# A change to a kernel

A Trainium2 kernel in raw Bass. Each change is traced through the code before it is run; then its result is given, and at the end why.

## The inputs

From the reference program:

~~~python
kernel_name = 'mk_conv_preact_d2_conv_nchw256_r2_909901'
_drawn_inputs = setup_inputs
def setup_inputs(seed: int=0):
    np.random.seed(seed)
    _w = jnp.asarray
    def _rec_inputs():
        import jax
        import jax.numpy as jnp
        _gk = jax.random.key(seed)
        x = -0.000125 + 0.9999 * jax.random.normal(jax.random.fold_in(_gk, 1), (2, 128, 128, 128), jnp.float32)
        return x
    x = _rec_inputs()
    def _L0_conv_setup():
        import jax, jax.numpy as jnp
        import numpy as np
        DIM = 128
        NUM_HEADS = 16
        WS = 8
        key = jax.random.key(seed)
        ks = jax.random.split(key, 6)
        B, C, H, W = (2, DIM, 128, 128)
        std = 1.0 / np.sqrt(C)
        x = jax.random.normal(ks[0], (B, C, H, W), dtype=jnp.float32)
        ac_w = jax.random.normal(ks[1], (C,), dtype=jnp.float32) * std
        ac_b = jax.random.normal(ks[2], (C,), dtype=jnp.float32) * 0.01
        qkv_w = jax.random.normal(ks[3], (3 * C, C), dtype=jnp.float32) * std
        proj_w = jax.random.normal(ks[4], (C, C), dtype=jnp.float32) * std
        proj_b = jax.random.normal(ks[5], (C,), dtype=jnp.float32) * 0.01
        return {'x': x, 'ac_w': ac_w, 'ac_b': ac_b, 'qkv_w': qkv_w, 'proj_w': proj_w, 'proj_b': proj_b}
    _L0_conv_all = _L0_conv_setup()
    _L0_conv_in = {k: v for k, v in _L0_conv_all.items() if k in ('ac_w', 'ac_b', 'qkv_w', 'proj_w', 'proj_b')}
    del _L0_conv_all
    def _L1_conv_setup():
        import jax, jax.numpy as jnp
        import numpy as np
        key = jax.random.key(seed)
        k1, k2, k3 = jax.random.split(key, 3)
        B, C, H, Wd = (16, 128, 56, 56)
        inp = jax.random.normal(k1, (B, C, H, Wd), dtype=jnp.float32)
        W = jax.random.normal(k2, (C, C, 3, 3), dtype=jnp.float32) / np.sqrt(C * 9)
        bias = jax.random.uniform(k3, (C, 1, 1), dtype=jnp.float32)
        return {'inp': inp, 'W': W, 'bias': bias}
    _L1_conv_all = _L1_conv_setup()
    _L1_conv_in = {k: v for k, v in _L1_conv_all.items() if k in ('W', 'bias')}
    del _L1_conv_all
    return {'x': x, 'L0_conv_ac_w': _L0_conv_in['ac_w'], 'L0_conv_ac_b': _L0_conv_in['ac_b'], 'L0_conv_qkv_w': _L0_conv_in['qkv_w'], 'L0_conv_proj_w': _L0_conv_in['proj_w'], 'L0_conv_proj_b': _L0_conv_in['proj_b'], 'L1_conv_W': _L1_conv_in['W'], 'L1_conv_bias': _L1_conv_in['bias']}
def setup_inputs(seed=0):
    import zlib
    import numpy as np
    out = dict(_drawn_inputs(seed))
    spreads = {}
    factors = {'L0_conv_ac_b': 40.345, 'L0_conv_proj_b': 5.661}
    for name, (base, spread) in spreads.items():
        noise = np.random.default_rng([zlib.crc32(name.encode()), seed]).standard_normal(out[name].shape)
        drawn = base * np.exp(spread * noise) if base else spread * noise
        out[name] = jnp.asarray(drawn.astype(out[name].dtype))
    for name, factor in factors.items():
        out[name] = (out[name] * factor).astype(out[name].dtype)
    return out
~~~

## The kernel

This version passes the check below. Parts that the changes do not touch are left out, as marked.

~~~python
from contextlib import ExitStack
import concourse.bass as bass
from concourse import mybir
F32 = mybir.dt.float32
F16 = mybir.dt.float16
ALU = mybir.AluOpType
ACT = mybir.ActivationFunctionType
AX = mybir.AxisListType
P = 128
BATCH = 2
C = 128
SIDE = 128
PIX = SIDE * SIDE
HEADS, HD, WS = 16, 8, 8
WIN = WS * WS
GROUPS, GC = 32, 4
EPS = 1e-5
UW = 8
UT = UW * WIN
# ... lines 20 to 33 stand in the diff
CONV_SCALE = 256.0
TINY = 1e-12
# ... lines 36 to 41 left out
ROW_TAPS = 3
MATS = PLANES * ROW_TAPS
LOADS = 8
# ... lines 45 to 58 stand in the diff
        w_hi = sb("w_hi", [P, 3, P], F16)
        w_lo = sb("w_lo", [P, 3, P], F16)
        pw = sb("pw", [P, P])
        c_hi = sb("c_hi", [P, MATS, P], F16)
        c_lo = sb("c_lo", [P, MATS, P], F16)
        ident = sb("ident", [P, P])
        share = sb("share", [P, P])
        vecs = sb("vecs", [P, 4])
        st = sb("st", [P, UNITS, 6])
        sc = sb("sc", [P, 24])
# ... lines 69 to 75 stand in the diff
            return work[:, at:at + n]
        aff = part(0, 512)
        gpre = part(512, 512)
        g32 = part(1024, 512)
        qk = part(1536, 1024).bitcast(F16).rearrange("p (s t) -> p s t", s=4)
        probs = part(2560, 2 * 1024).rearrange("p (s t) -> p s t", s=2)
        rec = [part(4608 + 32 * h, 32).rearrange("p (a e) -> p a e", e=2) for h in range(2)]
        o_n = [part(4672 + 256 * h, 256) for h in range(2)]
        o_t = part(5184, 512)
# ... lines 85 to 92 left out
        raw_proj = part(384, 128)
        raw_conv = part(640, C * TAPS).rearrange("p (i k) -> p i k", k=TAPS)
        mixed = part(1792, 2 * ROW_TAPS * C).rearrange("p (m k i) -> p m k i", m=2, k=ROW_TAPS)
        outer = part(2560, ROW_TAPS * C).rearrange("p (k i) -> p k i", k=ROW_TAPS)
        middle = part(2944, ROW_TAPS * C).rearrange("p (k i) -> p k i", k=ROW_TAPS)
        ones = work[0:2, 3328:3328 + P]
        ps = ctx.enter_context(nc.psum_tensor("ps", [P, 8, 512], F32))
# ... lines 100 to 106 stand in the diff
            names[name] = (s, per)
            return s
        aff_done = sem("aff_done"); gpre_done = sem("gpre_done"); g32_done = sem("g32_done")
        g_hi_done = sem("g_hi_done"); g_lo_done = sem("g_lo_done")
        q_done = sem("q_done"); k_done = sem("k_done"); v_done = sem("v_done")
        q_hi_done = sem("q_hi_done"); q_lo_done = sem("q_lo_done")
# ... lines 113 to 125 stand in the diff
        x_hi_done = sem("x_hi_done", PLANES); x_lo_done = sem("x_lo_done", PLANES)
        conv_done = sem("conv_done", PLANES); m0_out = sem("m0_out"); m1_out = sem("m1_out"); m2_out = sem("m2_out", 2)
        m3_out = sem("m3_out"); cadd_done = sem("cadd_done")
        out_done = sem("out_done", 16); next_in = sem("next_in", 16); nbn_done = sem("nbn_done")
        settled = sem("settled")
        w_in = sem("w_in"); x_in = [sem(f"x_in{i}") for i in range(LOADS)]; kept_done = sem("kept_done")
        pool_set = sem("pool_set"); pe_step = sem("pe_step"); act_step = sem("act_step")
        dve_step = sem("dve_step"); coef_ready = sem("coef_ready"); pads_zero = sem("pads_zero")
        aggr_done = sem("aggr_done"); gmean_done = sem("gmean_done"); dev_done = sem("dev_done")
        gvar_done = sem("gvar_done"); var_done = sem("var_done"); root_done = sem("root_done")
        amax_done = sem("amax_done"); diag_done = sem("diag_done"); scaled_done = sem("scaled_done")
# ... lines 137 to 139 left out
        def after(eng, s, unit, k=None):
            name = next(n for n, (h, _) in names.items() if h is s)
            per = names[name][1]
            eng.wait_ge(s, unit * per + (AHEAD * per + (per if k is None else k)))
            if eng is nc.sync:
                settle(eng)
        def settle(eng):
            eng.sem_inc(settled, 1)
        def pixels(u):
            return (u // ACROSS) * WS, (u % ACROSS) * UCOL
        block = ctx.enter_context(nc.Block())
        def iterations(eng, b, one, late=None):
# ... lines 152 to 167 stand in the diff
            with eng.Fori(0, (CUNITS - 4) // 2) as t:
                one(t * 2 + 2, 0, False, False)
                one(t * 2 + 3, 1, False, False)
            for t in range(CUNITS - 2, CUNITS):
                one(t, t % 2, False, t == CUNITS - 1)
        def peeled(i, k):
            return isinstance(i, int) and i == k
        def before_last(t):
            return 1 if peeled(t, CUNITS - 2) else 0
        def column(buf, s):
            return buf[:, :, s:s + SIDE - 1:2]
        def outputs(buf, s):
# ... lines 180 to 192 stand in the diff
            sp.dma_start(vecs[:, 3:4], conv_b.rearrange("c a b -> c (a b)")).then_inc(w_in, 16)
# ... lines 194 to 235 stand in the diff
                    after(sp, cadd_done, n)
                    after(sp, out_done, n - 1)
                    sp.dma_start(out[b, :, bass.ds(t * CROWS, CROWS), :], c_out[par][:, :, :]).then_inc(out_done, 16)
                def conv_one(t, par, top, bottom):
                    n = t + b * CUNITS
                    def refill(s, event):
                        sp.dma_start(img[:, bass.ds(s * CROWS, CROWS), :],
                                     x[b + 1, :, bass.ds(s * CROWS, CROWS), :]).then_inc(event, 16)
                    if b + 1 < BATCH and peeled(t, CUNITS - 2):
                        after(sp, cx_done, n + 1)
                        sp.wait_ge(kept_done, 2)
# ... lines 247 to 256 left out
                conv_units(sp, b, conv_one)
            after(sp, out_done, BATCH * CUNITS - 1)
        @block.gpsimd
        def _(pool):
            g = nc.gpsimd
            g.memset(ident[:, :], 0.0).then_inc(pool_set, 1)
            pool.wait_ge(pool_set, 1)
            g.memset(share[:, :], 1.0 / GC).then_inc(pool_set, 1)
# ... lines 265 to 308 stand in the diff
                        after(pool, res_done, n - 2)
                        g.tensor_tensor(here, here, res.rearrange("p (r c) -> p r c", r=WS), ALU.add).then_inc(x1_done, 1)
                def last_unit():
                    residual(CUNITS - 1, b * CUNITS - 1, 1, kept[1])
                iterations(pool, b, one, late=last_unit if b else None)
# ... lines 314 to 348 left out
        def _(act):
# ... lines 350 to 357 left out
            a.copy(w_hi[:, :, :], ps[:, 0, 0:3 * P].rearrange("p (t d) -> p t d", t=3)).then_inc(act_step, 1)
            act.wait_ge(pe_step, 4)
            a.copy(pw[:, :], ps[:, 1, 0:P]).then_inc(act_step, 1)
# ... lines 361 to 370 stand in the diff
                def one(i, m, on):
                    n = i + b * UNITS
                    def exps(d, p):
                        after(act, st_done, d, p + 1)
# ... lines 375 to 388 stand in the diff
                        after(act, q_done, n + 2)
                        after(act, q_sent, n + 1)
                        a.copy(qk[:, 1, :], ps[:, GA, :]).then_inc(q_hi_done, 1)
                    if "R" in on:
                        after(act, proj_done, n - 2)
                        after(act, x1_done, n - 3)
# ... lines 395 to 414 stand in the diff
                        row, col = pixels(i + 4)
                        if peeled(i, -4):
                            act.wait_ge(coef_ready, 2 * b + 1)
                            after(act, x_lo_done, b * CUNITS - 1)
# ... lines 419 to 437 stand in the diff
                    after(act, conv_done, n, 2)
                    after(act, out_done, n - 2)
                    a.activation(outputs(c_out[par], 1), ps[:, PLANES * par + 1, :], ACT.Identity,
                                 scale=ws[:, R_CONV:R_CONV + 1], bias=vecs[:, 3:4]).then_inc(m1_out, 1)
                def conv_one(t, par, top, bottom):
                    n = t + b * CUNITS
                    def normed(t, n, r0, r1):
                        after(act, even_planes, n - 1)
                        after(act, odd_planes, n - 1)
                        a.activation(cx[:, r0:r1, 1:1 + SIDE], img[:, bass.ds(t * CROWS - 1 + r0, r1 - r0), :],
                                     ACT.Identity, scale=cf[:, C_SLOPE:C_SLOPE + 1], bias=cf[:, C_OFF:C_OFF + 1]).then_inc(cx_done, 1)
                    def high(i, n):
                        after(act, (even_planes, odd_planes)[i % 2], n, i // 2 + 1)
                        after(act, conv_done, n - 1, i + 1)
                        a.copy(x_hi[:, i, :, :], plane[i]).then_inc(x_hi_done, 1)
# ... lines 453 to 469 left out
        def _(dve):
            v = nc.vector
            chain = [0]
            def link(ins):
# ... lines 474 to 485 stand in the diff
            link(v.reciprocal(ws[:, 6:8], am[:, 6:8]))
            for col, src, f in ((S_QKV, ws[:, 6:7], QKV_SCALE), (S_CONV, ws[:, 7:8], CONV_SCALE),
                                (R_QKV, am[:, 6:7], 1.0 / QKV_SCALE), (R_CONV, am[:, 7:8], 1.0 / CONV_SCALE)):
                link(v.tensor_scalar(ws[:, col:col + 1], src, f, None, ALU.mult))
            link(v.tensor_scalar(ws[:, 5:6], ws[:, R_QKV:R_QKV + 1], HD ** -0.5, None, ALU.mult))
# ... lines 491 to 502 left out
            for i in range(UNITS):
                if i % 4 == 0 and i <= 12:
                    if i == 0:
                        hi, lo, src = w_hi[:, :, :], w_lo[:, :, :], ps[:, 0, 0:3 * P]
                        dve.wait_ge(act_step, 1)
                    else:
                        j = i // 4 - 1
                        hi, lo, src = c_hi[:, 4 * j:4 * j + 4, :], c_lo[:, 4 * j:4 * j + 4, :], ps[:, 2 + j, :]
                        dve.wait_ge(act_step, 3 + j)
                    link(v.tensor_tensor(lo, src.rearrange("p (t d) -> p t d", d=P), hi, ALU.subtract))
                dve.wait_ge(x_in[i * LOADS // UNITS], 16)
                stats = v.bn_stats(st[:, i, :], flat[:, i * UT:(i + 1) * UT])
            link(stats)
            def norm(k):
# ... lines 517 to 526 left out
                v.tensor_scalar(gv, ps[:, NORM, 1:2], EPS, None, ALU.add).then_inc(var_done, 1)
# ... lines 528 to 535 left out
            for b in range(BATCH):
# ... lines 537 to 544 left out
                def one(i, m, on):
                    n = i + b * UNITS
                    def divide(d, h):
                        bank = ps[:, PV_B + h, 0:2 * HP * VC].rearrange("p (a c) -> p a c", c=VC)
                        after(dve, pv_done, d, 2 * h + 2)
                        v.reciprocal(rec[h], bank[:, :, 2 * HD:VC]).then_inc(rec_done, 1)
                        after(dve, rec_done, d, h + 1)
                        after(dve, ot_done, d - 1, h + 1)
                        v.tensor_tensor(o_n[h].rearrange("p (a e d) -> p a e d", e=2, d=HD),
                                        bank[:, :, 0:2 * HD].rearrange("p a (e d) -> p a e d", e=2),
                                        rec[h].unsqueeze(3).broadcast_to([P, 2 * HP, 2, HD]), ALU.mult).then_inc(o_done, 1)
                    def row_max(p):
# ... lines 557 to 564 stand in the diff
                    if "D" in on:
                        after(dve, m_hi_done, n)
                        v.scalar_tensor_tensor(out=m_pair[:, 1, :], in0=ps[0:PAIRS * HEADS, M_B, 0:P], scalar=1.0 / PAIR_MAX,
                                               in1=m_pair[:, 0, :], op0=ALU.mult, op1=ALU.subtract).then_inc(m_lo_done, 1)
# ... lines 569 to 584 stand in the diff
                    if "R" in on:
                        row, col = pixels(i - 2)
# ... lines 587 to 589 left out
                    if "C" in on:
                        row_max(3)
                    if "G" in on:
# ... lines 593 to 595 left out
                        v.scalar_tensor_tensor(out=gpre.rearrange("p (r c) -> p r c", r=WS),
# ... lines 597 to 599 left out
                                               op0=ALU.subtract, op1=ALU.mult).then_inc(gpre_done, 1)
# ... lines 601 to 618 left out
                def outputs_of(n, par, steps=(0, 1, 2, 3)):
                    for step in steps:
                        m, to, old, col, event = sums_of[step]
                        after(dve, (m1_out, m0_out, m0_out, m2_out)[step], n)
                        after(dve, conv_done, n, m + 1)
                        v.scalar_tensor_tensor(out=outputs(c_out[par], to), in0=ps[:, PLANES * par + m, :],
                                               scalar=ws[:, col:col + 1], in1=outputs(c_out[par], old),
                                               op0=ALU.mult, op1=ALU.add).then_inc(event, 1)
                def conv_one(t, par, top, bottom):
                    n = t + b * CUNITS
                    def even_plane(k, t, n):
# ... lines 630 to 637 left out
                        v.tensor_tensor(plane[2 * k], column(cx, a), column(cx, c), ALU.subtract).then_inc(even_planes, 1)
                    def low(i, n):
                        after(dve, x_hi_done, n, i + 1)
                        v.tensor_tensor(x_lo[:, i, :, :], plane[i], x_hi[:, i, :, :], ALU.subtract).then_inc(x_lo_done, 1)
# ... lines 642 to 681 left out
                if b + 1 < BATCH:
                    after(dve, nbn_done, CUNITS - 1)
# ... lines 684 to 690 stand in the diff
            t_.matmul(ps[:, 0, 0:2], ones[:, :], am[0:2, 4:6], start=True, stop=True).then_inc(pe_step, 1)
            pe.wait_ge(scaled_done, 1)
            for k in range(3):
                mm = t_.transpose(ps[:, 0, k * P:(k + 1) * P], raw_qkv[:, k, :], ident[:, :])
            mm.then_inc(pe_step, 1)
            mm = t_.transpose(ps[:, 1, 0:P], raw_proj, ident[:, :])
            mm.then_inc(pe_step, 1)
            pe.wait_ge(scaled_done, 2)
            for q in range(MATS):
                i, k = divmod(q, ROW_TAPS)
                src = mixed[:, i - 1, k, :] if i in (1, 2) else raw_conv[:, :, 3 * k + (0 if i == 0 else 2)]
                mm = t_.transpose(ps[:, 2 + q // 4, (q % 4) * P:(q % 4 + 1) * P], src, ident[:, :])
                if q % 4 == 3:
                    mm.then_inc(pe_step, 1)
            def norm_mean(k):
                pe.wait_ge(aggr_done, k + 1)
                t_.matmul(ps[:, NORM, 0:1], share[:, :], sc[:, 0:1], start=True, stop=True).then_inc(gmean_done, 1)
            def norm_variance(k):
                pe.wait_ge(dev_done, k + 1)
                t_.matmul(ps[:, NORM, 1:2], share[:, :], sc[:, 3:4], start=True, stop=True).then_inc(gvar_done, 1)
            def three(o, lhs_hi, lhs_lo, rhs_hi, rhs_lo, first=True, last=True):
                t_.matmul(o, lhs_hi, rhs_hi, start=first, stop=False)
                t_.matmul(o, lhs_lo, rhs_hi, start=False, stop=False)
                return t_.matmul(o, lhs_hi, rhs_lo, start=False, stop=last)
            norm_mean(0)
            norm_variance(0)
            for b in range(BATCH):
# ... lines 718 to 757 stand in the diff
                        after(pe, exp_done, d, p + 1)
                        if p == 0:
                            after(pe, v_out, d)
                        if p % 2 == 0:
                            after(pe, o_done, d - 1, p // 2 + 1)
                        if p == 2 and "D" in on:
                            after(pe, m_lo_done, d + 1)
# ... lines 765 to 773 stand in the diff
                        after(pe, o_done, d, h + 1)
                        for a in range(2):
                            mm = t_.transpose(ps[:, GA, h * 256 + a * P:h * 256 + a * P + P], o_n[h][:, a * P:a * P + P],
                                              ident[:, :])
                        mm.then_inc(ot_done, 1)
# ... lines 779 to 839 stand in the diff
                norm_variance(2 * b + 1)
                def conv_one(t, par, top, bottom):
                    n = t + b * CUNITS
                    for i in range(PLANES):
# ... lines 844 to 846 left out
                        for k in range(ROW_TAPS):
                            q = i * ROW_TAPS + k
                            mm = three(ps[:, bank, :], c_hi[:, q, :], c_lo[:, q, :],
                                       x_hi[:, i, k:k + CROWS, :], x_lo[:, i, k:k + CROWS, :],
                                       first=(k == 0), last=(k == ROW_TAPS - 1))
                        mm.then_inc(conv_done, 1)
# ... lines 853 to 876 left out
~~~

## The check

Each version is built for the chip and then run in the instruction-level simulator with its race detector on. The run must end, and the outputs must be finite and agree with the reference within bounds. A version can fail by a data race, a semaphore race, a deadlock, NaN or inf, wrong values, a read of memory that it has not written, or a refusal by the build. The simulator fills memory that was never written with NaN and refuses most reads of bytes that still belong to an earlier tile.

## Change 1, to the kernel above

~~~diff
--- before.py
+++ after.py
@@ -20,14 +20,16 @@
 UCOL = UW * WS
 ACROSS = SIDE // UCOL
 UNITS = PIX // UT
-HG, HJ = 4, 4
+HR, HG, HJ = 2, 4, 2
 PAIRS = UW // 2
 PARTS = 3
 ROWS = HJ * HD * PARTS
-MROWS = 2 * HJ
+HROWS = HD * PARTS
 HP = HEADS // 2
 VC = 2 * HD + 2
 BUFS = 3
+TWO = 2
+TURN = 6
 G_MAX = 6.0
 PAIR_MAX = 4096.0
 QKV_SCALE = PAIR_MAX / (G_MAX * C)
@@ -45,14 +47,15 @@
 AHEAD = 4
 def build(nc, x, ac_w, ac_b, qkv_w, proj_w, proj_b, conv_w, conv_b, out):
     stackd = nc.dram_tensor("stack_scratch", [BUFS, 2, P, PARTS, UT], F16, kind="Internal").ap()
-    maxd = nc.dram_tensor("max_scratch", [BUFS, PAIRS * HEADS, 2, P], F16, kind="Internal").ap()
     ctx = ExitStack()
     with ctx:
         def sb(name, shape, dt=F32):
             return ctx.enter_context(nc.sbuf_tensor(name, shape, dt))
         img = sb("img", [P, SIDE, SIDE])
-        q_stack = sb("q_stack", [P, BUFS, HG, UT], F16)
-        k_stack = sb("k_stack", [P, BUFS, HG, HJ, UT], F16)
+        q_pl = sb("q_pl", [P, TWO, HG, UT], F16)
+        k_bd = sb("k_bd", [P, TWO, HG, HJ, UT], F16)
+        k_pl = sb("k_pl", [P, TWO, HG, UT], F16)
+        q_bd = sb("q_bd", [P, TWO, HG, HJ, UT], F16)
         v_ext = sb("v_ext", [P, BUFS, UW, HP, VC])
         g_hi = sb("g_hi", [P, BUFS, UT], F16)
         g_lo = sb("g_lo", [P, BUFS, UT], F16)
@@ -69,7 +72,7 @@
         cf = sb("cf", [P, 12])
         am = sb("am", [P, 8])
         ws = sb("ws", [P, 8])
-        m_all = sb("m_all", [P, 2, HG, PAIRS, HJ])
+        m_all = sb("m_all", [P, 2, HEADS, PAIRS])
         m_pair = sb("m_pair", [PAIRS * HEADS, 2, P], F16)
         work = sb("work", [P, 8468])
         def part(at, n):
@@ -100,7 +103,6 @@
         S_B, ST_B, PV_B, GA, GB = 0, 2, 4, 6, 7
         M_B = PV_B + 1
         NORM = 0
-        mask4 = sb("mask4", [P, HJ])
         names = {}
         def sem(name, per=1):
             s = ctx.enter_context(nc.semaphore(name))
@@ -113,13 +115,14 @@
         k_hi_done = sem("k_hi_done"); k_lo_done = sem("k_lo_done")
         v_out = sem("v_out", 2)
         q_sent = sem("q_sent", 32); k_sent = sem("k_sent", 32)
-        q_in = sem("q_in", 16); k_in = sem("k_in", 64)
+        qc_in = sem("qc_in", 32); kc_in = sem("kc_in", 64)
+        qd_in = sem("qd_in", 64); kd_in = sem("kd_in", 32)
         s_done = sem("s_done", 4); max_done = sem("max_done", 4)
         mt_done = sem("mt_done"); m_hi_done = sem("m_hi_done"); m_lo_done = sem("m_lo_done")
-        m_sent = sem("m_sent", 16); m_in = sem("m_in", 16)
+        m_in = sem("m_in", 64)
         st_done = sem("st_done", 4); exp_done = sem("exp_done", 4); pv_done = sem("pv_done", 4)
         rec_done = sem("rec_done", 2); o_done = sem("o_done", 2)
-        ot_done = sem("ot_done", 2); ot_out = sem("ot_out", 2)
+        ot_done = sem("ot_done", 2); ot_out = sem("ot_out")
         proj_done = sem("proj_done"); res_done = sem("res_done"); x1_done = sem("x1_done")
         bn_done = sem("bn_done")
         cx_done = sem("cx_done"); even_planes = sem("even_planes", 2); odd_planes = sem("odd_planes", 2)
@@ -152,16 +155,16 @@
             def active(i):
                 return {s for s, lead in (("G", 4), ("H", 3), ("B", 2), ("C", 1), ("D", 0), ("E", -1), ("R", -2))
                         if 0 <= i + lead < UNITS}
-            first, turns = 2, (UNITS - 6) // BUFS
+            first, turns = 2, (UNITS - 6) // TURN
             for i in range(-4, first):
                 if i == -2 and late:
                     late()
-                one(i, i % BUFS, active(i))
+                one(i, i % TURN, active(i))
             with eng.Fori(0, turns) as t:
-                for k in range(BUFS):
-                    one(t * BUFS + (first + k), (first + k) % BUFS, active(first))
-            for i in range(first + turns * BUFS, UNITS + 2):
-                one(i, i % BUFS, active(i))
+                for k in range(TURN):
+                    one(t * TURN + (first + k), (first + k) % TURN, active(first))
+            for i in range(first + turns * TURN, UNITS + 2):
+                one(i, i % TURN, active(i))
         def conv_units(eng, b, one):
             one(0, 0, True, False)
             one(1, 1, False, False)
@@ -180,13 +183,15 @@
             return buf.rearrange("p r (c e) -> p (r c) e", e=2)[:, :, s]
         def v_heads(e):
             rows = slice(64 * e, 64 * e + 64)
-            return ps[rows, GB, :].rearrange("p (a d) -> p a d", d=HD)
+            return ps[rows, GA, :].rearrange("p (a d) -> p a d", d=HD)
         A_SLOPE, A_OFF, A_MEAN, C_SLOPE, C_OFF = 0, 1, 2, 3, 4
         S_QKV, S_CONV, R_QKV, R_CONV, R_EXP, R_RES, R_MINUS = 0, 1, 2, 3, 4, 5, 6
         @block.sync
         def _(sp):
             sp.dma_start(raw_qkv, qkv_w.rearrange("(t d) c -> d t c", t=3)).then_inc(w_in, 16)
-            sp.dma_start(raw_proj, proj_w).then_inc(w_in, 16)
+            for c in range(2):
+                sp.dma_start(raw_proj.rearrange("o (a j c d) -> o a j c d", j=HJ, c=2, d=HD)[:, :, :, c, :],
+                             proj_w.rearrange("o (a c j d) -> o a c j d", c=2, j=HJ, d=HD)[:, :, c, :, :]).then_inc(w_in, 16)
             sp.dma_start(raw_conv, conv_w.rearrange("o i h w -> o i (h w)")).then_inc(w_in, 16)
             for i, v in enumerate((ac_w, ac_b, proj_b)):
                 sp.dma_start(vecs[:, i:i + 1], v.rearrange("(c a) -> c a", a=1)).then_inc(w_in, 16)
@@ -194,42 +199,55 @@
             rows = SIDE // LOADS
             for i in range(LOADS):
                 sp.dma_start(img[:, rows * i:rows * i + rows, :], x[0, :, rows * i:rows * i + rows, :]).then_inc(x_in[i], 16)
-            sp.wait_ge(pool_set, 12)
-            sp.wait_ge(act_step, 9)
+            sp.wait_ge(pool_set, 10)
             for b in range(BATCH):
                 def one(i, m, on):
                     n = i + b * UNITS
-                    n_r = HD * PARTS
-                    def write(d, mb, which):
-                        lo, hi, into, sent = ((q_lo_done, q_hi_done, q_in, q_sent),
-                                              (k_lo_done, k_hi_done, k_in, k_sent))[which]
-                        after(sp, into, d - 1)
+                    def write(d, which):
+                        lo, hi, sent = ((q_lo_done, q_hi_done, q_sent), (k_lo_done, k_hi_done, k_sent))[which]
                         after(sp, lo, d)
                         after(sp, hi, d)
-                        to = stackd[mb, which]
+                        to = stackd[(m + 2) % BUFS, which]
                         sp.dma_start(to[:, 0:2, :], qk[:, 2 * which:2 * which + 2, :]).then_inc(sent, 16)
                         sp.dma_start(to[:, 2, :], qk[:, 1 + which, :]).then_inc(sent, 16)
+                    def plain(to, src, event):
+                        rows = src.rearrange("(r g a) s t -> r (a s) g t", r=HR, g=HG)
+                        for r in range(HR):
+                            sp.dma_start(to[64 * r:64 * r + ROWS, :, :], rows[r]).then_inc(event, 16)
+                    def spread(to, src, event):
+                        rows = src.rearrange("(r g j d) s t -> r j (d s) g t", r=HR, g=HG, j=HJ)
+                        for r in range(HR):
+                            for j in range(HJ):
+                                at = 64 * r + HROWS * j
+                                sp.dma_start(to[at:at + HROWS, :, j, :], rows[r, j]).then_inc(event, 16)
                     if "D" in on:
-                        after(sp, m_in, n - 1)
                         after(sp, m_hi_done, n)
                         after(sp, m_lo_done, n)
-                        sp.dma_start(maxd[m], m_pair[:, :, :]).then_inc(m_sent, 16)
-                        after(sp, m_sent, n)
-                        after(sp, st_done, n - BUFS)
-                        sp.dma_start(q_stack[ROWS:ROWS + MROWS, m, :, :].rearrange("r g (p t) -> r (g p) t", p=PAIRS),
-                                     maxd[m].rearrange("(a j) s t -> (j s) a t", j=HJ)).then_inc(m_in, 16)
+                        after(sp, st_done, n - TWO)
+                        for r in range(HR):
+                            for k in range(2):
+                                at = 64 * r + ROWS + k
+                                sp.dma_start(q_bd[at:at + 1, m % TWO, :, :, :].rearrange("o g j (p t) -> o (g j p) t", p=PAIRS),
+                                             m_pair[32 * r:32 * r + 32, k, :]).then_inc(m_in, 16)
                     if "B" in on:
-                        d, mb = n + 2, (m + 2) % BUFS
-                        k_rows = stackd[mb, 1].rearrange("(g j d) s t -> j (d s) g t", g=HG, j=HJ)
-                        write(d, mb, 0)
-                        write(d, mb, 1)
-                        after(sp, q_sent, d)
-                        after(sp, st_done, d - BUFS)
-                        sp.dma_start(q_stack[0:ROWS, mb, :, :],
-                                     stackd[mb, 0].rearrange("(g r) s t -> (r s) g t", g=HG)).then_inc(q_in, 16)
-                        after(sp, k_sent, d)
-                        for j in range(HJ):
-                            sp.dma_start(k_stack[n_r * j:n_r * j + n_r, mb, :, j, :], k_rows[j]).then_inc(k_in, 16)
+                        after(sp, qd_in, n)
+                        after(sp, kd_in, n)
+                        write(n + 2, 1)
+                        write(n + 2, 0)
+                        after(sp, kc_in, n + 1)
+                        after(sp, qc_in, n + 1)
+                        after(sp, k_sent, n + 2)
+                        after(sp, s_done, n)
+                        spread(k_bd[:, m % TWO, :, :, :], stackd[(m + 2) % BUFS, 1], kc_in)
+                        after(sp, q_sent, n + 2)
+                        plain(q_pl[:, m % TWO, :, :], stackd[(m + 2) % BUFS, 0], qc_in)
+                    if "C" in on:
+                        if "B" not in on:
+                            after(sp, qd_in, n)
+                            after(sp, kd_in, n)
+                        after(sp, st_done, n + 1 - TWO)
+                        spread(q_bd[:, (m + 1) % TWO, :, :, :], stackd[(m + 1) % BUFS, 0], qd_in)
+                        plain(k_pl[:, (m + 1) % TWO, :, :], stackd[(m + 1) % BUFS, 1], kd_in)
                 iterations(sp, b, one)
                 def store(t, par):
                     n = t + b * CUNITS
@@ -265,44 +283,37 @@
             pool.wait_ge(pool_set, 2)
             g.memset(ones[:, :], 1.0).then_inc(pool_set, 1)
             pool.wait_ge(pool_set, 3)
-            g.memset(mask4[ROWS:P, :], -PAIR_MAX).then_inc(pool_set, 1)
+            g.memset(m_all[:, 1, :, :], 0.0).then_inc(pool_set, 1)
             pool.wait_ge(pool_set, 4)
-            g.memset(m_all[:, 1, :, :, :], 0.0).then_inc(pool_set, 1)
-            pool.wait_ge(pool_set, 5)
             g.affine_select(out=ident[:, :], in_=ident[:, :], compare_op=ALU.not_equal, fill=1.0,
                             base=0, pattern=[[-1, P]], channel_multiplier=1).then_inc(pool_set, 1)
-            pool.wait_ge(pool_set, 6)
+            pool.wait_ge(pool_set, 5)
             sv = share[:, :].rearrange("p (a c) -> p a c", c=GC)
             g.affine_select(out=sv, in_=sv, compare_op=ALU.is_ge, fill=0.0,
                             base=0, pattern=[[-GC, GROUPS], [0, GC]], channel_multiplier=1).then_inc(pool_set, 1)
-            pool.wait_ge(pool_set, 7)
-            mv = mask4[ROWS:P, :]
-            g.affine_select(out=mv, in_=mv, compare_op=ALU.is_ge, fill=0.0,
-                            base=0, pattern=[[-2, HJ]], channel_multiplier=1).then_inc(pool_set, 1)
-            pool.wait_ge(pool_set, 8)
+            pool.wait_ge(pool_set, 6)
             g.affine_select(out=sv, in_=sv, compare_op=ALU.is_ge, fill=0.0,
                             base=GC - 1, pattern=[[GC, GROUPS], [0, GC]], channel_multiplier=-1).then_inc(pool_set, 1)
+            pool.wait_ge(pool_set, 7)
+            g.memset(k_bd[:, :, :, :, :].bitcast(F32), 0.0).then_inc(pool_set, 1)
+            pool.wait_ge(pool_set, 8)
+            g.memset(q_bd[:, :, :, :, :].bitcast(F32), 0.0).then_inc(pool_set, 1)
             pool.wait_ge(pool_set, 9)
-            g.affine_select(out=mv, in_=mv, compare_op=ALU.is_ge, fill=0.0,
-                            base=1, pattern=[[2, HJ]], channel_multiplier=-1).then_inc(pool_set, 1)
+            g.memset(k_pl[:, :, :, :], -PAIR_MAX).then_inc(pool_set, 1)
             pool.wait_ge(pool_set, 10)
-            g.memset(k_stack[:, :, :, :, :].bitcast(F32), 0.0).then_inc(pool_set, 1)
+            g.memset(v_ext[:, :, :, :, :], 0.0).then_inc(pool_set, 1)
             pool.wait_ge(pool_set, 11)
-            g.memset(q_stack[ROWS:P, :, :, :], 0.0).then_inc(pool_set, 1)
-            pool.wait_ge(pool_set, 12)
-            g.memset(v_ext[:, :, :, :, :], 0.0).then_inc(pool_set, 1)
-            pool.wait_ge(pool_set, 13)
             ve = v_ext[:, :, :, :, :].rearrange("p m w h v -> p (m w h) v")
             g.memset(ve[0:64, :, 2 * HD:2 * HD + 1], 1.0).then_inc(pool_set, 1)
-            pool.wait_ge(pool_set, 14)
+            pool.wait_ge(pool_set, 12)
             g.memset(ve[64:P, :, 2 * HD + 1:VC], 1.0).then_inc(pool_set, 1)
-            pool.wait_ge(pool_set, 15)
+            pool.wait_ge(pool_set, 13)
             for b in range(BATCH):
                 def one(i, m, on):
                     n = i + b * UNITS
                     if "H" in on:
                         after(pool, g_hi_done, n + 3)
-                        g.tensor_tensor(g_lo[:, m, :], g32, g_hi[:, m, :], ALU.subtract).then_inc(g_lo_done, 1)
+                        g.tensor_tensor(g_lo[:, m % BUFS, :], g32, g_hi[:, m % BUFS, :], ALU.subtract).then_inc(g_lo_done, 1)
                     if "R" in on:
                         row, col = pixels(i - 2)
                         here = img[:, bass.ds(row, WS), bass.ds(col, UCOL)]
@@ -361,10 +372,6 @@
             for j in range(MATS // 4):
                 act.wait_ge(pe_step, 5 + j)
                 a.copy(c_hi[:, 4 * j:4 * j + 4, :], ps[:, 2 + j, :].rearrange("p (t d) -> p t d", d=P)).then_inc(act_step, 1)
-            act.wait_ge(pool_set, 11)
-            for j in range(HJ):
-                rows = k_stack[ROWS:ROWS + MROWS, :, :, j, :].rearrange("p m g t -> p (m g) t")
-                a.activation(rows, rows, ACT.Identity, bias=mask4[ROWS:ROWS + MROWS, j:j + 1]).then_inc(act_step, 1)
             for b in range(BATCH):
                 root(2 * b)
                 act.preload_act_table_set("natural_log_exp_and_others")
@@ -375,14 +382,18 @@
                         after(act, pv_done, d, p - 1)
                         a.activation(probs[:, p % 2, :], ps[:, ST_B:ST_B + 2, :].rearrange("p w t -> p (w t)"), ACT.Exp,
                                      scale=ws[:, R_EXP:R_EXP + 1]).then_inc(exp_done, 1)
-                    def turned(d, h):
-                        after(act, ot_done, d, h + 1)
+                    def turned(d):
+                        after(act, ot_done, d)
                         after(act, proj_done, d - 1)
-                        a.copy(o_t[:, 256 * h:256 * h + 256], ps[:, GA, 256 * h:256 * h + 256]).then_inc(ot_out, 1)
+                        a.copy(o_t, ps[:, GA, :]).then_inc(ot_out, 1)
                     if "D" in on:
                         after(act, mt_done, n)
-                        after(act, m_sent, n - 1)
+                        after(act, m_in, n - 1)
                         a.mul(m_pair[:, 0, :], ps[0:PAIRS * HEADS, M_B, 0:P], 1.0 / PAIR_MAX).then_inc(m_hi_done, 1)
+                    if "B" in on:
+                        after(act, k_done, n + 2)
+                        after(act, k_sent, n + 1)
+                        a.copy(qk[:, 2, :], ps[:, GB, :]).then_inc(k_hi_done, 1)
                     if "E" in on:
                         exps(n - 1, 2)
                     if "B" in on:
@@ -395,20 +406,23 @@
                         a.activation(res.rearrange("p (y n x) -> p n y x", y=WS, n=UW),
                                      ps[:, GB, :].rearrange("p (n y x) -> p n y x", y=WS, n=UW), ACT.Identity,
                                      scale=ws[:, R_QKV:R_QKV + 1], bias=vecs[:, 2:3]).then_inc(res_done, 1)
+                    if "E" in on:
+                        exps(n - 1, 3)
                     if "B" in on:
-                        after(act, k_done, n + 2)
-                        after(act, k_sent, n + 1)
-                        a.copy(qk[:, 2, :], ps[:, GB, :]).then_inc(k_hi_done, 1)
-                    if "E" in on:
-                        exps(n - 1, 3)
+                        mb = (m + 2) % BUFS
+                        if peeled(i, -2) and b == 0:
+                            act.wait_ge(pool_set, 13)
+                        after(act, v_done, n + 2)
+                        after(act, pv_done, n + 2 - BUFS)
+                        for e in range(2):
+                            a.copy(v_ext[64 * e:64 * e + 64, mb, :, :, HD * e:HD * e + HD].rearrange("p w h d -> p (w h) d"),
+                                   v_heads(e)).then_inc(v_out, 1)
                     if "H" in on:
                         after(act, g32_done, n + 3)
                         after(act, v_done, n)
                         if peeled(i, -2) and b:
                             after(act, cadd_done, b * CUNITS - 1)
-                        a.copy(g_hi[:, m, :], g32).then_inc(g_hi_done, 1)
-                    if "E" in on:
-                        turned(n - 1, 0)
+                        a.copy(g_hi[:, m % BUFS, :], g32).then_inc(g_hi_done, 1)
                     if "D" in on:
                         exps(n, 0)
                     if "G" in on:
@@ -419,19 +433,10 @@
                         after(act, gpre_done, n + 3)
                         a.activation(aff.rearrange("p (r c) -> p r c", r=WS), img[:, bass.ds(row, WS), bass.ds(col, UCOL)],
                                      ACT.Identity, scale=cf[:, A_SLOPE:A_SLOPE + 1], bias=cf[:, A_OFF:A_OFF + 1]).then_inc(aff_done, 1)
-                    if "B" in on:
-                        mb = (m + 2) % BUFS
-                        if peeled(i, -2) and b == 0:
-                            act.wait_ge(pool_set, 15)
-                        after(act, v_done, n + 2)
-                        after(act, pv_done, n + 2 - BUFS)
-                        for e in range(2):
-                            a.copy(v_ext[64 * e:64 * e + 64, mb, :, :, HD * e:HD * e + HD].rearrange("p w h d -> p (w h) d"),
-                                   v_heads(e)).then_inc(v_out, 1)
                     if "D" in on:
                         exps(n, 1)
                     if "E" in on:
-                        turned(n - 1, 1)
+                        turned(n - 1)
                 iterations(act, b, one, late=(lambda: first_out(b * CUNITS - 1, 1)) if b else None)
                 root(2 * b + 1)
                 def first_out(n, par):
@@ -474,12 +479,12 @@
                 chain[0] += 1
                 ins.then_inc(dve_step, 1)
                 dve.wait_ge(dve_step, chain[0])
-            dve.wait_ge(w_in, 16 * 7)
+            dve.wait_ge(w_in, 16 * 8)
             v.tensor_reduce(am[:, 0:1], raw_qkv, AX.XY, ALU.max, apply_absolute_value=True).then_inc(amax_done, 1)
             v.tensor_reduce(am[:, 1:2], raw_conv, AX.XY, ALU.max, apply_absolute_value=True).then_inc(amax_done, 1)
             dve.wait_ge(pe_step, 1)
             link(v.tensor_reduce(am[0:2, 2:3], ps[0:2, 0, 0:P], AX.X, ALU.max))
-            dve.wait_ge(pool_set, 6)
+            dve.wait_ge(pool_set, 5)
             v.tensor_scalar(am[0:2, 4:6], ident[0:2, 0:2], am[0:2, 2:3], None, ALU.mult).then_inc(diag_done, 1)
             dve.wait_ge(pe_step, 2)
             link(v.tensor_scalar(am[:, 6:8], ps[:, 0, 0:2], TINY, None, ALU.max))
@@ -557,8 +562,8 @@
                         after(dve, s_done, n + 1, p + 1)
                         if p == 0:
                             after(dve, mt_done, n)
-                        v.tensor_reduce(m_all[:, 0, :, p, :],
-                                        ps[:, S_B:S_B + 2, :].rearrange("p h (g j k) -> p (h g) j k", g=2, k=WIN), AX.X,
+                        v.tensor_reduce(m_all[:, 0, :, p],
+                                        ps[:, S_B:S_B + 2, :].rearrange("p r (a k) -> p (r a) k", k=WIN), AX.X,
                                         ALU.max).then_inc(max_done, 1)
                     if peeled(i, 0) and b:
                         after(dve, out_done, b * CUNITS - 1)
@@ -569,16 +574,15 @@
                     if "C" in on:
                         row_max(0)
                     if "B" in on:
+                        after(dve, k_hi_done, n + 2)
+                        v.tensor_tensor(qk[:, 3, :], ps[:, GB, :], qk[:, 2, :], ALU.subtract).then_inc(k_lo_done, 1)
+                    if "E" in on:
+                        divide(n - 1, 0)
+                    if "B" in on:
                         after(dve, q_hi_done, n + 2)
                         v.tensor_tensor(qk[:, 0, :], ps[:, GA, :], qk[:, 1, :], ALU.subtract).then_inc(q_lo_done, 1)
-                    if "E" in on:
-                        divide(n - 1, 0)
                     if "C" in on:
                         row_max(1)
-                    if "B" in on:
-                        after(dve, k_hi_done, n + 2)
-                        v.tensor_tensor(qk[:, 3, :], ps[:, GB, :], qk[:, 2, :], ALU.subtract).then_inc(k_lo_done, 1)
-                    if "C" in on:
                         row_max(2)
                     if "E" in on:
                         divide(n - 1, 1)
@@ -684,7 +688,7 @@
         @block.tensor
         def _(pe):
             t_ = nc.tensor
-            pe.wait_ge(pool_set, 10)
+            pe.wait_ge(pool_set, 7)
             pe.wait_ge(amax_done, 2)
             t_.transpose(ps[0:2, 0, 0:P], am[:, 0:2], ident[:, :]).then_inc(pe_step, 1)
             pe.wait_ge(diag_done, 1)
@@ -718,40 +722,44 @@
                 def one(i, m, on):
                     n = i + b * UNITS
                     mb = (m + 2) % BUFS
-                    mc = (m + 1) % BUFS
                     me = (m - 1) % BUFS
                     def project(which, bank, event):
                         three(ps[:, bank, :], w_hi[:, which, :], w_lo[:, which, :],
                               g_hi[:, mb, :], g_lo[:, mb, :]).then_inc(event, 1)
                     def v_rows():
-                        r_hi, r_lo = (r[:, 2, :].rearrange("p (h e d) -> p e h d", e=2, d=HD) for r in (w_hi, w_lo))
+                        r_hi, r_lo = (r[:, 2, :].rearrange("p (a c x) -> p a c x", c=2, x=HJ * HD) for r in (w_hi, w_lo))
                         for w in range(UW):
                             tok = slice(w * WIN, (w + 1) * WIN)
                             l_hi, l_lo = g_hi[:, mb, tok], g_lo[:, mb, tok]
                             for k, (lhs, rhs) in enumerate(((l_hi, r_hi), (l_lo, r_hi), (l_hi, r_lo))):
                                 for e in range(2):
-                                    mm = t_.matmul(ps[64 * e:64 * e + 64, GB, tok], lhs, rhs[:, e, :, :],
+                                    mm = t_.matmul(ps[64 * e:64 * e + 64, GA, tok], lhs, rhs[:, :, e, :],
                                                    start=(k == 0), stop=(k == 2))
                         mm.then_inc(v_done, 1)
                     def scores(p):
                         after(pe, max_done, n + 1, p)
-                        for h in range(2):
-                            for gg in range(2):
-                                for w in range(2):
-                                    tok = slice((2 * p + w) * WIN, (2 * p + w + 1) * WIN)
-                                    mm = t_.matmul(ps[64 * w:64 * w + 64, S_B + h, gg * 256:gg * 256 + 256],
-                                                   q_stack[0:ROWS, mc, 2 * h + gg, tok],
-                                                   k_stack[0:ROWS, mc, 2 * h + gg, :, tok], start=True, stop=True)
+                        settle(pe)
+                        for g in range(HG):
+                            for w in range(2):
+                                tok = slice((2 * p + w) * WIN, (2 * p + w + 1) * WIN)
+                                for r in range(HR):
+                                    rows = slice(64 * r, 64 * r + ROWS)
+                                    mm = t_.matmul(ps[64 * w:64 * w + 64, S_B + r, g * P:g * P + P],
+                                                   q_pl[rows, (m + 1) % TWO, g, tok], k_bd[rows, (m + 1) % TWO, g, :, tok],
+                                                   start=True, stop=True)
                         mm.then_inc(s_done, 1)
                     def scores_t(d, md, p):
                         after(pe, exp_done, d, p)
+                        settle(pe)
                         for w in range(2):
                             tok = slice((2 * p + w) * WIN, (2 * p + w + 1) * WIN)
-                            for hp in range(HP):
-                                g, j = hp // 2, 2 * (hp % 2)
-                                for e in range(2):
-                                    mm = t_.matmul(ps[64 * e:64 * e + 64, ST_B + w, hp * WIN:(hp + 1) * WIN],
-                                                   k_stack[:, md, g, j + e, tok], q_stack[:, md, g, tok],
+                            for g in range(HG):
+                                h, c = g // 2, g % 2
+                                for r in range(HR):
+                                    rows = slice(64 * r, 64 * r + ROWS + 2)
+                                    at = w * 256 + h * P
+                                    mm = t_.matmul(ps[64 * c:64 * c + 64, ST_B + r, at:at + P],
+                                                   k_pl[rows, md % TWO, g, tok], q_bd[rows, md % TWO, g, :, tok],
                                                    start=True, stop=True)
                         mm.then_inc(st_done, 1)
                     def weigh(d, md, p):
@@ -765,9 +773,9 @@
                         for hp in range(HP):
                             col = (p % 2) * HP * VC + hp * VC
                             for w in range(2):
-                                at = w * HP * WIN + hp * WIN
+                                at = (hp // 4) * 512 + w * 256 + (hp % 4) * WIN
                                 mm = t_.matmul(ps[64 * w:64 * w + 64, PV_B + p // 2, col:col + VC],
-                                               probs[:, p % 2, at:at + WIN], v_ext[:, md, 2 * p + w, hp, :],
+                                               probs[:, p % 2, at:at + WIN], v_ext[:, md % BUFS, 2 * p + w, hp, :],
                                                start=True, stop=True)
                         mm.then_inc(pv_done, 1)
                     def turn(d, h):
@@ -779,61 +787,65 @@
                     def output(d):
                         after(pe, ot_out, d)
                         t_.matmul(ps[:, GB, :], pw[:, :], o_t, start=True, stop=True).then_inc(proj_done, 1)
-                    if "C" in on:
-                        after(pe, q_in, n + 1)
-                        after(pe, k_in, n + 1)
-                        scores(0)
-                    if "E" in on:
-                        weigh(n - 1, me, 1)
+                    me = (m - 1) % TURN
                     if "B" in on:
                         after(pe, g_lo_done, n + 2)
-                        after(pe, q_lo_done, n + 1)
-                        after(pe, ot_out, n - 2)
+                        after(pe, res_done, n - 3)
+                        if "R" not in on:
+                            after(pe, k_lo_done, n + 1)
                         if peeled(i, -2) and b:
                             after(pe, m3_out, b * CUNITS - 1)
+                        project(1, GB, k_done)
+                    if "C" in on:
+                        after(pe, qc_in, n + 1)
+                        after(pe, kc_in, n + 1)
+                        scores(0)
+                    if "E" in on:
+                        weigh(n - 1, me, 1)
+                        scores_t(n - 1, me, 2)
+                    if "B" in on:
+                        after(pe, v_out, n + 1)
+                        after(pe, ot_out, n - 2)
                         project(0, GA, q_done)
-                    if "E" in on:
-                        scores_t(n - 1, me, 2)
-                    if "R" in on:
-                        if "C" in on:
-                            after(pe, v_out, n + 1)
-                        output(n - 2)
                     if "C" in on:
                         scores(1)
                     if "E" in on:
                         weigh(n - 1, me, 2)
+                    if "R" in on:
+                        if "B" in on:
+                            after(pe, k_lo_done, n + 2)
+                        after(pe, res_done, n - 3)
+                        output(n - 2)
+                    if "E" in on:
+                        scores_t(n - 1, me, 3)
                     if "B" in on:
-                        after(pe, v_out, n + 1)
-                        after(pe, res_done, n - 2)
-                        project(1, GB, k_done)
-                    if "E" in on:
-                        scores_t(n - 1, me, 3)
-                        if "B" in on:
-                            after(pe, q_lo_done, n + 2)
-                        after(pe, ot_out, n - 2)
-                        turn(n - 1, 0)
+                        after(pe, q_lo_done, n + 2)
+                        v_rows()
                     if "C" in on:
                         scores(2)
                     if "E" in on:
                         weigh(n - 1, me, 3)
                     if "D" in on:
                         after(pe, m_in, n)
+                        after(pe, qd_in, n)
+                        after(pe, kd_in, n)
                         scores_t(n, m, 0)
-                    if "B" in on:
-                        after(pe, k_lo_done, n + 2)
-                        v_rows()
+                    if "E" in on:
+                        if "B" in on:
+                            after(pe, v_out, n + 2)
+                        after(pe, ot_out, n - 2)
+                        turn(n - 1, 0)
                     if "C" in on:
                         scores(3)
                     if "D" in on:
                         weigh(n, m, 0)
                         scores_t(n, m, 1)
                     if "E" in on:
-                        after(pe, ot_out, n - 1, 1)
                         turn(n - 1, 1)
                     if "C" in on:
                         after(pe, o_done, n - 1)
                         after(pe, max_done, n + 1)
-                        t_.transpose(ps[:, M_B, 0:P], m_all[:, :, :, :, :].rearrange("p e g a j -> p (e g a j)"),
+                        t_.transpose(ps[:, M_B, 0:P], m_all[:, :, :, :].rearrange("p e h a -> p (e h a)"),
                                      ident[:, :]).then_inc(mt_done, 1)
                 iterations(pe, b, one)
                 norm_mean(2 * b + 1)
~~~

### Trace

**1. The hunks in order.**
- Constants: `HJ` 4→2, so `ROWS` = 2·8·3 = 48; `HROWS` = 24, `HR` = 2, `TWO` = 2, `TURN` = 6.
- `maxd` goes. `q_stack`/`k_stack` become `q_pl`, `k_bd`, `k_pl`, `q_bd`, two slots each.
- `m_all` becomes [P, 2, 16, 4]; `mask4` goes.
- Semaphores: `qc_in` 32, `kc_in` 64, `qd_in` 64, `kd_in` 32, `m_in` 64, `ot_out` 1; `q_in`, `k_in`, `m_sent` go.
- `iterations` turns by 6. `v_heads` reads bank GA (6).
- SP: `raw_proj` loaded permuted by two DMAs; new scratch reads; maxima go directly to `q_bd`.
- Pool: setup renumbered to 13, `m % BUFS` in H.
- ACT: mask loop removed; K copy first, v copies earlier, one `turned`.
- DVE: wait 16·8, `pool_set` 5, new `row_max`, K before Q.
- PE: row-tiled `scores`/`scores_t`, new `weigh` offset, reordered body, `settle(pe)`.

**2. Space.** The old stacks take 12288 + 49152 = 61440 bytes per partition. The new four take 8192 + 16384 + 8192 + 16384 = 49152. `m_all` stays at 128 floats. Space shrinks.

**3. Loop indices.** `UNITS` = 32, turns = 26//6 = 4, so the loop covers 2..25 and the tail 26..33. With i = 6t+2+k, m = i % 6, hence m % 3 = i % 3 and m % 2 = i % 2. i = -4 gives m = 2, and (-4) % 3 = 2. Every printed slot use takes `% BUFS` or `% TWO`; `me` is redefined modulo 6 and reduced inside the helpers. 32 is even, so two-slot parity carries into batch 1.

**4. Setup counts.** `pool_set`: ident 1, share 2, ones 3, `m_all` 4, ident select 5, share selects 6 and 7, `k_bd` 8, `q_bd` 9, `k_pl` 10, `v_ext` 11, ones columns 12 and 13. DVE waits 5, PE 7, SP 10, ACT 13: each covers what it needs. `w_in`: qkv 1, proj 2, conv 1, vecs 3, conv_b 1 = 8. `act_step` now ends at 2+3 = 5; the printed waits reach 3+j = 5 at most.

**5. Scratch reads and row order.** `plain` gives partition 64r + (8j+d)·3 + s. `spread` gives 64r + 24j + 3d + s. These are equal. Parts: q is (lo, hi, hi), k is (hi, lo, hi), so the products are lo·hi, hi·lo, hi·hi. Transfers: `plain` 2 DMAs = 32, `spread` 4 = 64, maxima 4 = 64; all match `per`. Unwritten block-diagonal parts hold the memset zero. `k_pl` rows 48, 49, 112 and 113 keep -4096.

**6. Maxima.** `row_max` reads bank r, column g·128+j·64, so the head index is 8r+2g+j. The transpose puts row h·4+a in `m_pair`. The DMA takes rows 32r..32r+31 to `(g j p)`, i.e. (2g+j)·4+p, the same order. -4096·(hi+lo) subtracts the maximum. Source [32,128] against destination [1,32,128] has equal counts; whether the builder accepts the extra unit dimension is not shown. The `raw_proj` DMA has four dimensions (128, 4, 2, 8), one partition and three in-row, and the same remark applies.

**7. Heads through V and projection.** `scores_t` places head (r, g=2h+c, j) at partitions 64c, bank r, column w·256+h·128+j·64. In `weigh`, hp = 4r+2h+j gives (hp//4)·512 + w·256 + (hp%4)·64, the same. `v_rows` picks weight columns 32(2r+h)+16e+8j+d, which is head 8r+4h+2e+j. Output channels are ordered (a, j, c, d), and `raw_proj` is loaded as `o (a j c d)` from `o (a c j d)`. Values agree.

**8. Row tiles.** Could two row tiles write one bank? The Trainium skill's PSUM page says different row tiles must not access the same bank together. `scores` uses `S_B + r` and `scores_t` uses `ST_B + r`; starts are 0 and 64, with 48 or 50 rows inside a 64-row tile. Output starts are 0 or 64 too, M = 64, N = 128. Every matmul is its own `start=True, stop=True` group, so no open sum is cleared.

**9. DMA reuse, SP at n = 5.** D writes the rows of `q_bd` slot 1 after `st_done` 3, its previous reader. B waits `qd_in` 5 and `kd_in` 5, then writes scratch slot 7%3 = 1, last read for unit 4. It waits `kc_in` 6, `qc_in` 6, `k_sent` 7 and `s_done` 5 before `k_bd` slot 1, and `q_sent` 7 before `q_pl`. C waits `st_done` 4 before slot 0 of `q_bd`/`k_pl`.
Can a wait be met by a later unit's increments? Each `kc_in`/`qc_in`/`qd_in`/`kd_in` issue follows a wait on the previous unit's full count; at i = 30, without B, the extra `if "B" not in on` supplies it. For `m_in`, ACT waits n-1 before `m_hi_done` n, which SP waits on. Batch 1, i = -2 writes slot 0, last read for unit 30 (waited); i = -1 writes slot 1 after `qd_in` 31. Closed.

**10. Bank GA.** Per iteration: `project(0)` after `v_out` n+1 and `ot_out` n-2; `v_rows` after `q_lo_done` n+2; `turn(0)` after `v_out` n+2; then `turn(1)`, and `turned` reads once after the full `ot_done`. The next `project(0)` waits `ot_out` n-1.

**11. Bank GB.** `project(1)` waits `res_done` n-3 and, without R, `k_lo_done` n+1. At i = 2 R is on for the first time, so that wait is skipped, and no `output` ran at i = 1 to wait `k_lo_done` 3. Is K's read of unit 3 finished? At i = 1, `v_rows` waited `q_lo_done` 3, and DVE issues K's subtraction before Q's. The Trainium skill's PSUM page calls the VectorE queue strict FIFO, but issue order alone is not completion. DVE also waits `rec_done` of `divide(0,0)` between them, and PE waits `max_done` 2 at the end of i = 1, several DVE instructions later. The ordering holds through in-order execution, with no direct wait of its own. From i = 3 on, `output` waits `k_lo_done` n+2 directly.

**12. Deadlock, middle iteration n.** PE `project(1)` → ACT K copy → DVE `k_lo`. PE `scores(0)` needs SP's previous trip only. `weigh(1)` and `scores_t(2)` feed `exps(2)` and `divide(0)`. `project(0)` → `q_hi` → `q_lo` → SP write. `output` needs `k_lo`, already earlier on DVE. `v_rows` needs `q_lo`; DVE reaches it before `row_max(1)`. `weigh(3)` needs `exps(3)`, issued before the v copies; the copies' `pv_done` n-1 is met by `weigh(3)`, before the `turn(0)` that waits on them. `scores_t(n,0)` needs `m_in` n, sent in SP's D part, and `qd_in` n, sent one trip before. SP's C part waits `st_done` n-1, done mid-iteration. `turned` is last on ACT. No cycle appears.

**13. Remaining.** Bank 5: the maxima transpose waits `o_done` n-1, and `weigh(2)` waits `m_lo_done`. `m_all` is rewritten after `mt_done` n. `qk` is rewritten after `k_sent`/`q_sent`. `v_ext` slot (m+2)%3 waits `pv_done` n-1. `settled` gets increments from SP and PE, and no printed line waits on it. At batch 1, PE's first `project(1)` into bank 7 is preceded by `m3_out`; the conv step table is left out.

**14. Weighing.** No certain fault was found. The riskiest new access is `project(1, GB, …)` at i = 2, closed by `after(pe, q_lo_done, n + 2)` and `after(pe, max_done, n + 1)` of i = 1 together with DVE's order. Residual risk lies in the builder's view of the two new DMA shapes. The forecast is a pass.

Verdict before the run: it passes the check (chance of passing: 77 in 100).

### Result

The version passed the check. It also gave the right result on a Trainium2 chip.

## Why change 1 passed

A near version failed with a semaphore race:

~~~text
SemaphoreRace: SP (I-173) increments semaphore 117:qd_in from 320 to 336 and is not ordered after PE (I-7164)'s wait for it >= 320, which can be met by SP (I-127) (incremented it to 272), SP (I-128) (incremented it to 288), SP (I-129) (incremented it to 304), SP (I-130) (incremented it to 320) and also by SP (I-128) (incremented it to 288), SP (I-129) (incremented it to 304), SP (I-130) (incremented it to 320) and this update: on hardware the wait may pass after either.
~~~

From that version to this one:

~~~diff
--- before.py
+++ after.py
@@ -231,8 +231,10 @@
                                              m_pair[32 * r:32 * r + 32, k, :]).then_inc(m_in, 16)
                     if "B" in on:
-                        after(sp, qd_in, n - 1)
-                        after(sp, kd_in, n - 1)
+                        after(sp, qd_in, n)
+                        after(sp, kd_in, n)
                         write(n + 2, 1)
                         write(n + 2, 0)
+                        after(sp, kc_in, n + 1)
+                        after(sp, qc_in, n + 1)
                         after(sp, k_sent, n + 2)
                         after(sp, s_done, n)
@@ -241,4 +243,7 @@
                         plain(q_pl[:, m % TWO, :, :], stackd[(m + 2) % BUFS, 0], qc_in)
                     if "C" in on:
+                        if "B" not in on:
+                            after(sp, qd_in, n)
+                            after(sp, kd_in, n)
                         after(sp, st_done, n + 1 - TWO)
                         spread(q_bd[:, (m + 1) % TWO, :, :, :], stackd[(m + 1) % BUFS, 0], qd_in)
~~~

The easiest place to break is a count shared by DMAs of neighbouring units. One unit's `spread` into `q_bd` raises `qd_in` by 16 four times. With `AHEAD` = 4, unit 0 takes it from 256 to 320, and PE's `after(pe, qd_in, n)` for unit 0 waits for 320.

SP issues unit 1's `spread` in the C part at n = 0. The near version had waited only `after(sp, qd_in, n - 1)`, which is 256 there. Unit 1's first DMA (I-173, 320 to 336) could therefore be in flight with unit 0's (I-127 to I-130), and three of unit 0's increments plus I-173's also reach 320. PE could then read `q_bd` before unit 0 had landed.

Here `after(sp, qd_in, n)` makes SP see 320 before it issues I-173. The `kd_in` wait does the same for `k_pl`. The `kc_in` and `qc_in` waits on n + 1 precede the loads for n + 2. At i = 30, B is off while C is on, so `if "B" not in on` supplies the `qd_in` and `kd_in` waits.

The rule comes from the message; the Trainium skill's DMA page also warns that a later DMA's increments can fill an earlier one's count on a shared semaphore. The message names only the `qd_in` pair; the same fault on `kd_in` is likely.

The trace in hindsight. The forecast was right. Step 9 decided it: it asked whether a later unit could meet a wait and closed `kc_in`, `qc_in`, `qd_in` and `kd_in` with the right waits, including i = 30.

Step 11 is false in "From i = 3 on, `output` waits `k_lo_done` n+2 directly": R is on at i = 2, so `output` already waits `k_lo_done` 4 there. Its closure of i = 2 rests on DVE order, and the pass shows that the checker accepts it.

Step 3 covers batch parity only for two slots. For three, `v_ext` slot 0 is last used by unit 30 while unit 32 waits `pv_done` 29; `after(act, v_done, n + 2)` closes it.

Step 6's doubt about both DMA shapes is settled by the build. Step 13 left the conv step table open.

To carry over. When several DMAs per unit share one counting semaphore and the issuing queue runs a unit ahead, check that it issues the next unit's first DMA only after a wait for the previous unit's full count, its own or one that the issue is ordered after, also in peeled trips where the block holding that wait is off.
